# A change to a kernel

A Trainium2 kernel in raw Bass. Each change is traced through the code before it is run; then its result is given, and at the end why.

## The inputs

From the reference program:

~~~python
kernel_name = 'mk_xattn_ffn_d4_seqx_r8_9af2fc'
~~~

The reference program's inputs, by name, type and shape:

~~~text
x: float32 [16, 256, 128]
ctx_512: float32 [16, 1601, 64]
L0_xattn_Wk: float32 [128, 128]
L0_xattn_bk: float32 [128]
L0_xattn_Wq: float32 [128, 128]
L0_xattn_bq: float32 [128]
L0_xattn_Wv: float32 [128, 128]
L0_xattn_bv: float32 [128]
L0_xattn_Wck: float32 [64, 128]
L0_xattn_bck: float32 [128]
L0_xattn_Wcq: float32 [128, 128]
L0_xattn_bcq: float32 [128]
L0_xattn_Wcv: float32 [64, 128]
L0_xattn_bcv: float32 [128]
L0_xattn_Wp: float32 [128, 128]
L0_xattn_bp: float32 [128]
L0_ffn_hasher_w: float32 [32, 128]
L0_ffn_keys: float32 [32, 32]
L0_ffn_values_down: float32 [32, 128, 32]
L0_ffn_values_up: float32 [32, 32, 128]
L0_ffn_scale: float32 [1]
L1_xattn_Wq: float32 [128, 128]
L1_xattn_Wkv: float32 [256, 64]
L1_xattn_Wo: float32 [128, 128]
L1_ffn_w1: float32 [512, 128]
L1_ffn_conv_w: float32 [512, 1, 3]
L1_ffn_conv_b: float32 [512]
L1_ffn_w2: float32 [128, 512]
L2_xattn_ln1_g: float32 [128]
L2_xattn_ln1_b: float32 [128]
L2_xattn_ln2_g: float32 [128]
L2_xattn_ln2_b: float32 [128]
L2_xattn_a1_wq: float32 [16, 128, 32]
L2_xattn_a1_wk: float32 [16, 128, 32]
L2_xattn_a1_wv: float32 [16, 128, 32]
L2_xattn_a1_li1_w: float32 [512, 128]
L2_xattn_a1_li1_b: float32 [128]
L2_xattn_a1_lnx_g: float32 [128]
L2_xattn_a1_lnx_b: float32 [128]
L2_xattn_a1_lny_g: float32 [128]
L2_xattn_a1_lny_b: float32 [128]
L2_xattn_a1_ln3_g: float32 [128]
L2_xattn_a1_ln3_b: float32 [128]
L2_xattn_a1_li2_w: float32 [128, 512]
L2_xattn_a1_li2_b: float32 [512]
L2_xattn_a1_li3_w: float32 [512, 128]
L2_xattn_a1_li3_b: float32 [128]
L2_xattn_a2_wq: float32 [16, 128, 32]
L2_xattn_a2_wk: float32 [16, 64, 32]
L2_xattn_a2_wv: float32 [16, 64, 32]
L2_xattn_a2_li1_w: float32 [512, 128]
L2_xattn_a2_li1_b: float32 [128]
L2_xattn_a2_lnx_g: float32 [128]
L2_xattn_a2_lnx_b: float32 [128]
L2_xattn_a2_lny_g: float32 [64]
L2_xattn_a2_lny_b: float32 [64]
L2_xattn_a2_ln3_g: float32 [128]
L2_xattn_a2_ln3_b: float32 [128]
L2_xattn_a2_li2_w: float32 [128, 512]
L2_xattn_a2_li2_b: float32 [512]
L2_xattn_a2_li3_w: float32 [512, 128]
L2_xattn_a2_li3_b: float32 [128]
L2_ffn_Wg: float32 [8, 128]
L2_ffn_ln_scale: float32 [8, 128]
L2_ffn_ln_bias: float32 [8, 128]
L2_ffn_W1: float32 [8, 128, 32]
L2_ffn_b1: float32 [8, 32]
L2_ffn_W2: float32 [8, 32, 128]
L2_ffn_b2: float32 [8, 128]
L3_xattn_Wq: float32 [128, 128]
L3_xattn_bq: float32 [128]
L3_xattn_Wk: float32 [64, 128]
L3_xattn_bk: float32 [128]
L3_xattn_Wv: float32 [64, 128]
L3_xattn_bv: float32 [128]
L3_xattn_Wo: float32 [128, 128]
L3_xattn_bo: float32 [128]
L3_ffn_Wg: float32 [16, 128]
L3_ffn_We_gate: float32 [16, 64, 128]
L3_ffn_We_up: float32 [16, 64, 128]
L3_ffn_We_down: float32 [16, 128, 64]
L3_ffn_Ws_gate: float32 [256, 128]
L3_ffn_Ws_up: float32 [256, 128]
L3_ffn_Ws_down: float32 [128, 256]
L3_ffn_Wsg: float32 [1, 128]
~~~

## The kernel

This version passes the check below. Parts that the changes do not touch are left out, as marked.

~~~python
from contextlib import ExitStack
import concourse.bass as bass
from concourse import mybir
F32 = mybir.dt.float32
BF16 = mybir.dt.bfloat16
U32 = mybir.dt.uint32
ALU = mybir.AluOpType
ACT = mybir.ActivationFunctionType
AX = mybir.AxisListType
P = 128
BATCH, TOK, C, CC, NKEY = 16, 256, 128, 64, 1601
HEADS = 16
QUADS = HEADS // 4
QT = TOK // P
# ... lines 15 to 55 left out
class Mem:
    def __init__(self, nc, ctx, stage):
        self.nc, self.ctx, self.stage = nc, ctx, stage
    def __call__(self, name, shape, dt=F32):
        return self.ctx.enter_context(self.nc.sbuf_tensor(f"{self.stage}_{name}", shape, dt))
# ... lines 61 to 75 left out
def ln_stats(dve, S, L, tiles, rows=None):
    for t, x in enumerate(tiles):
        ins = dve.bn_stats(L.st[0:x.shape[0], t, :], x)
    L.chain(ins)
    for t, x in enumerate(tiles):
        ins = dve.bn_aggr(L.mv[0:x.shape[0], t, :], L.st[0:x.shape[0], t, :])
# ... lines 82 to 106 left out
class Source:
    def __init__(self, nk, mask, idx0, unit0, quad0):
        self.nk, self.mask = nk, mask
# ... lines 110 to 113 left out
    def unit(self, k):
        nc_ = len(self.chunks)
        return k // (4 * nc_), k // nc_ % 4, k % nc_
class Core:
    def __init__(self, G, sb, scale, bufs):
        self.S4, self.bank, self.ident = G.S4, G.bank, G.ident
        self.scale = scale
        self.probs = sb("probs", [P, bufs, 4 * TOK])
        self.unit_max = sb("unit_max", [P, QT, 4, 4])
        self.negmax = sb("negmax", [P, 2, QT, 4])
        self.negmax_row = sb("negmax_row", [4, 2, TOK], BF16)
PIECES = 4
class Ev:
# ... lines 127 to 133 stand in the diff
def plan8(sources):
    cross, own = sources[0], sources[1:]
    steps = [(s, g, t) for s in sources for g in range(QUADS) for t in range(s.T)]
    end = len(steps)
    total = BATCH * end
    at, units_at, taken = {}, {}, {}
    def put(n, place, kind, b, **k):
        e = Ev(kind, **k)
        e.batch = b
        at.setdefault((n // 2 * 2, place), []).append(e)
        return e
    def evac(n, place, e):
        done = put(n, place, "evac", e.batch)
# ... lines 147 to 150 left out
    def last(n, kind, b, **k):
# ... lines 152 to 154 left out
        taken[n] = kind
        e = put(n, "last", kind, b, **k)
        evac(n + 2, "late", e)
        return n
    for b in range(BATCH):
        base = b * end
        windows = [(cross, g, base + cross.T * (g - 1) - SPACE8, base + cross.T * g - SPACE8) for g in range(QUADS)]
        windows[0] = (cross, 0, base - SPACE8 - cross.T, base - SPACE8)
        free = base + cross.T * (QUADS - 1) - SPACE8
        for s in own:
            for g in range(QUADS):
                windows.append((s, g, free, free + s.T))
                free += s.T
# ... lines 168 to 174 stand in the diff
            put(n + 2, "late", "row", b, s=s, g=g)
    for b in range(BATCH):
        ahead, base = (b - 1) * end, b * end
        for c in range(len(cross.chunks)):
            first(ahead + 2 * c, "k_cross", b, c=c)
            put(ahead + 2 * c, "rest", "split", b, j=c)
        put(ahead, "rest", "ln_stats", b)
        put(ahead, "rest", "ln_rstd", b)
        put(ahead + 2, "rest", "ln_apply", b)
        n = last(ahead + 4, "x_turned", b)
        n = last(n + 2, "q", b)
        if own:
            n = last(n + 2, "k_own", b)
        put(n + 2, "rest", "split", b, j=len(cross.chunks))
        for part in range(3):
            put(n + 2, "rest", "write_k", b, part=part)
        for part in range(3):
            put(n + 2, "rest", "write_q", b, part=part)
        put(n + 2, "rest", "stack", b)
        for j in range((cross.T + 3) // 4):
            first(ahead + 10 + 2 * j, "v_cross", b, j=j)
        if own:
            last(ahead + 18, "v_own", b)
        done = base
        n = base
        for quad in range(QUADS * len(sources)):
            done += sources[quad // QUADS].T
            n = last(max(n + 2, done - done % 2 + 2 * (done % 2 == 0)), "quad_out", b, quad=quad)
        put(base + end, "rest", "x_res", b)
        n = last(n + 4, "heads_turned", b)
        last(n + 2, "proj", b)
    plan, gone = [], 0
    for n0 in range(-end, max(n for n, _ in at) + 2, 2):
# ... lines 208 to 225 stand in the diff
            upto = n0 + int(n0 < total and steps[n0 % end][2] == steps[n0 % end][0].T - 1)
            for i in range(gone, upto):
                s, g, t = steps[i % end]
                plan.append(Ev("pv", s=s, g=g, t=t, i=i))
                plan[-1].batch = i // end
            gone = max(gone, upto)
        plan += at.get((n0, "rest"), []) + at.get((n0, "last"), [])
    return plan
def schedule8(sources):
    cross = sources[0]
    plan = plan8(sources)
    turns, projected, n, u, q, masked, reduced = {}, {}, 0, 0, 0, 0, 0
    by_row = [0, 0]
    pv_of, taken, turned_at, masked_of, emptied = {}, {}, {}, {}, {}
    for e in plan:
        if e.kind == "pv":
# ... lines 242 to 244 left out
            e.masked = masked_of.get(e.i)
            e.emptied = emptied.get((e.batch - 1, quad))
            if e.t == e.s.T - 1:
                taken[e.batch, quad] = len(taken) + 1
        if e.kind == "unit":
            a = e.s.row_tile(e.k)
# ... lines 251 to 257 left out
        if e.kind in SIDE8:
            e.n = n
            n += 1
            if e.kind in ("k_cross", "q", "k_own"):
                projected[e.batch, e.c if e.kind == "k_cross" else len(cross.chunks)] = n
            if e.kind == "quad_out":
                e.taken = taken[e.batch, e.quad]
                emptied[e.batch, e.quad] = n
        if e.kind == "split":
            e.after = projected[e.batch, e.j]
        if e.kind == "turn":
            e.q = q
            turns[e.s, e.g, e.batch] = q
            turned_at[q] = n
            q += 1
        if e.kind == "row":
            e.q = turns[e.s, e.g, e.batch]
# ... lines 275 to 281 stand in the diff
            e.free = pv_of.get(e.i - BUFS8)
    for e in plan:
        if e.kind == "unit" and e.last:
            e.read = turned_at.get(e.q - 2)
        if e.kind == "stack":
            e.after_row = turns.get((cross, 2, e.batch - 1))
    return plan, q
class Source8(Source):
    def __init__(self, nk, mask):
        super().__init__(nk, mask, 0, 0, 0)
        self.full = nk // 512
        self.chunks = [(512 * c, min(512, nk - 512 * c)) for c in range((nk + 511) // 512)]
        self.NU = QT * 4
        self.UNITS = QT * 4 * self.full + 2
    def row_tile(self, k):
        return k % 2
    def unit8(self, k):
        if self.full and k >= QT * 4 * self.full:
            return None, None, k % 2, self.full
        j, rest = k // 2 % 2, k // 4
        return rest % QT, j, k % 2, rest // QT
def attention8(nc, G, stage, x_in, x_out, w, with_self):
    sources = [Source8(NKEY, None)] + [Source8(TOK, "causal")] * with_self
    ns = len(sources)
    cross = sources[0]
    KW = sum(s.nk for s in sources)
    k_col = [sum(s.nk for s in sources[:i]) for i in range(ns)]
    q_col = [KW + i * TOK for i in range(ns)]
    W = KW + ns * TOK
    n_quads = QUADS * ns
    n_pieces = len(cross.chunks) + 1
    tail_keys = NKEY - 512 * cross.full
    stack_dram = nc.dram_tensor(f"{stage}_stack_dram", [SLOTS, P, W], BF16, kind="Internal").ap()
    with ExitStack() as ctx:
# ... lines 316 to 319 left out
        ctxT = [sb(f"ctxT{p}", [CC, NKEY]) for p in range(2)]
# ... lines 321 to 325 left out
        stack = [sb(f"stack{p}", [P, HEADS // 2, W], BF16) for p in range(2)]
# ... lines 327 to 344 left out
        score_bank = [G.S4[:, 0, 0, :], G.S4[:, 0, 1, :], G.S4[:, 1, 0, :]]
        max_bank = [G.S4[:, 1, 1, :], G.bank[2][:, :], G.bank[3][:, :]]
        out_bank, side_bank = G.bank[0], G.bank[1]
        S = Sems(nc, ctx, stage, ["ones_in", "ahead_in", "x_res_in", "ln_done", "side_ps", "side_done", "part0", "left",
                                  "part1", "part2", "parts_out", "stacked_first", "stacked_rest", "max_in0", "max_in1", "max_scores0", "max_scores1",
                                  "max_taken", "max_rows", "scores0", "scores1", "probs", "masked", "pv", "heads_out",
# ... lines 351 to 361 left out
        with nc.Block() as block:
# ... lines 363 to 372 left out
            def _(dve):
# ... lines 374 to 383 left out
                for held in stack:
                    dve.memset(held[:, :, KW:W], 0.0)
        def rows(a, depth):
            return slice(64 * a, 64 * a + depth)
        def keys_of(s, qt, c):
            c0, n = s.chunks[c]
            return (c0, min(n, (qt + 1) * P)) if s.mask else (c0, n)
        def first_query(s, t):
            return t * P if s.mask else 0
        def rows_in(turn):
            return 16 * (turn // 2 + 1)
        def piece(j):
            return slice(*cross.chunks[j][0:1], sum(cross.chunks[j])) if j < n_pieces - 1 else slice(NKEY, W)
        def idx(e):
            return sources.index(e.s)
        def quad_of(e):
            return idx(e) * QUADS + e.g
        def is_tail(e):
            return e.s is cross and e.s.unit8(e.k)[0] is None
# ... lines 403 to 417 left out
        plan, n_turns = schedule8(sources)
        steps_in = sum(s.T for s in sources) * QUADS
        outs = SLOTS * (2 + with_self)
        def program_sync(sp):
            for held in stack:
                for a in range(2):
                    sp.dma_start(held[64 * a + 48:64 * a + 64, :, 0:KW],
                                 ones_k[:, :].rearrange("p (j n) -> p j n", j=1).to_broadcast([16, HEADS // 2, KW])
                                 ).then_inc(S["ones_in"], 16)
            for e in plan:
# ... lines 428 to 431 left out
                if e.kind == "write_k":
                    sp.wait_ge(S[f"part{e.part}"], n_pieces * (made + 1) - 1)
                    if e.part == 0 and made >= 1:
                        sp.wait_ge(S["stacked_first"], 32 * made)
                        sp.wait_ge(S["stacked_rest"], 96 * made)
                    for slot in range(SLOTS):
                        if K_PART[slot] == e.part:
                            sp.dma_start(stack_dram[slot][:, 0:NKEY], parts[:, e.part, 0:NKEY]).then_inc(S["parts_out"], 16)
                if e.kind == "write_q":
                    sp.wait_ge(S[f"part{e.part}"], n_pieces * (made + 1))
                    for slot in range(SLOTS):
                        if Q_PART[slot] == e.part:
                            sp.dma_start(stack_dram[slot][:, KW:W], parts[:, e.part, KW:W]).then_inc(S["parts_out"], 16)
                        if with_self and K_PART[slot] == e.part:
                            sp.dma_start(stack_dram[slot][:, NKEY:KW], parts[:, e.part, NKEY:KW]).then_inc(S["parts_out"], 16)
                    if e.part == 2 and ahead < BATCH:
                        sp.dma_start(ctxT[to][:, :], G.ctxT[ahead]).then_inc(S["ahead_in"], 16)
                        sp.dma_start(x_sb[to][:, :, :], x_in[ahead].rearrange("(t p) c -> p t c", p=P)).then_inc(S["ahead_in"], 16)
                if e.kind == "stack":
                    sp.wait_ge(S["parts_out"], 16 * outs * (made + 1))
                    if made >= 2:
                        sp.wait_ge(S["probs"], 2 * steps_in * (made - 1))
                    for g in range(QUADS):
                        if g == QUADS // 2 and e.after_row is not None:
                            sp.wait_ge(S[f"max_in{e.after_row % 2}"], rows_in(e.after_row))
                        for a in range(2):
                            sp.dma_start(stack[p][64 * a:64 * a + 48, 2 * g:2 * g + 2, :],
                                         stack_dram.rearrange("s (d j a) n -> a (s d) j n", j=8, a=2)[a][:, 2 * g:2 * g + 2, :]
                                         ).then_inc(S["stacked_rest" if g else "stacked_first"], 16)
                if e.kind == "proj":
                    sp.wait_ge(S["side_done"], e.n + 1)
                    sp.dma_start(x_out[e.batch].rearrange("(t p) c -> p t c", p=P), res[:, :, :]).then_inc(S["x_out"], 16)
            for k in range(2):
                sp.wait_ge(S[f"max_in{k}"], rows_in(n_turns - 1 - (n_turns - 1 - k) % 2))
# ... lines 466 to 511 stand in the diff
                    if e.s.mask:
                        pe.wait_ge(S["masked"], e.masked)
                    else:
                        pe.wait_ge(S["probs"], 2 * e.i + 2)
                    if e.t == 0 and e.taken >= 1:
                        pe.wait_ge(S["heads_out"], e.taken)
                    q0 = first_query(e.s, e.t)
                    for h in range(4):
                        o = (h % 2 * 2 + h // 2) * TOK
                        ins = pe.matmul(out_bank[32 * h:32 * h + V8, q0:TOK], v[0:n, e.t, 4 * e.g + h, :],
                                        A.probs[0:n, held, o + q0:o + TOK], start=(e.t == 0), stop=(e.t == e.s.T - 1),
                                        skip_group_check=True)
                    ins.then_inc(S["pv"], 1)
                if e.kind in SIDE8:
                    if e.n >= 1:
                        pe.wait_ge(S["side_done"], e.n)
                    if e.kind == "turn":
                        pe.wait_ge(S["max_rows"], e.q + 1)
                        for qt in range(QT):
                            ins = pe.transpose(side_bank[0:4, qt * P:(qt + 1) * P], A.negmax[:, e.q % 2, qt, :], A.ident[:, :])
                    if e.kind == "k_cross":
                        if made >= 1:
                            pe.wait_ge(S["ahead_in"], 32 * made)
                        c0, n = cross.chunks[e.c]
                        ins = pe.matmul(side_bank[:, 0:n], wk[0][:, :], ctxT[b][:, c0:c0 + n], start=True, stop=True)
                    if e.kind == "v_cross":
                        for t in range(4 * e.j, min(4 * e.j + 4, cross.T)):
                            k0, n = cross.tiles[t]
                            ins = pe.matmul(side_bank[0:n, t % 4 * P:(t % 4 + 1) * P], ctxT[b][:, k0:k0 + n], wv[0][:, :],
# ... lines 541 to 567 left out
        def program_act(act):
            for e in plan:
                p, made = e.batch % 2, e.batch
                if e.kind == "row":
                    act.wait_ge(S["side_done"], e.after)
                    c0 = q_col[idx(e)]
                    act.dma_start(stack[p][63:P:64, 2 * e.g:2 * e.g + 2, c0:c0 + TOK],
                                  A.negmax_row[0:4, e.q % 2, :]).then_inc(S[f"max_in{e.q % 2}"], 16)
                if e.kind == "exp":
                    n, b, a = e.s.tiles[e.t][1], e.i % BUFS8, e.part
                    if e.free and a == 0:
                        act.wait_ge(S["pv"], e.free)
                    q0 = first_query(e.s, e.t)
                    act.wait_ge(S[f"scores{a}"], e.i + 1)
                    act.activation(by_pair(A.probs[0:n, b, a * 512:(a + 1) * 512])[:, :, q0:TOK],
                                   by_pair(score_bank[(2 * e.i + a) % 3][0:n, :])[:, :, q0:TOK],
                                   ACT.Exp, scale=A.scale).then_inc(S["probs"], 1)
# ... lines 585 to 589 left out
                if e.kind == "evac" and e.job.kind not in ("quad_out", "proj"):
                    e = e.job
                    act.wait_ge(S["side_ps"], e.n + 1)
                    if e.kind == "turn":
# ... lines 594 to 611 left out
                    if e.kind == "q":
                        for i in range(ns):
                            ins = act.activation(qk[:, q_col[i]:q_col[i] + TOK], side_bank[:, i * TOK:(i + 1) * TOK],
                                                 ACT.Identity, bias=bq[i][:, 0:1])
                    if e.kind == "k_own":
                        ins = act.activation(qk[:, NKEY:KW], side_bank[:, 0:TOK], ACT.Identity, bias=bk[1][:, 0:1])
# ... lines 618 to 622 left out
        def program_dve(dve):
            chain = Chain(dve, S["dve_own"])
            for e in plan:
                p, made = e.batch % 2, e.batch
                if e.kind == "unit":
                    qt, j, a, c = e.s.unit8(e.k)
                    bank = max_bank[e.u % 3]
                    dve.wait_ge(S[f"max_scores{a}"], e.of_row + 1)
                    if is_tail(e):
                        ins = dve.tensor_reduce(unit_max[:, e.g % 2, :, 2 * a:2 * a + 2, c],
                                                bank[:, 0:4 * tail_keys].rearrange("p (t j n) -> p t j n", t=QT, j=2), AX.X, ALU.max)
                    elif e.s.mask == "causal":
                        n = keys_of(e.s, qt, c)[1]
                        if e.u >= 2:
                            dve.wait_ge(S["max_taken"], e.u - 1)
                        ins = dve.tensor_tensor_reduce(junk[:, e.u % 2, 0:n], bank[:, 0:n], G.past[:, qt, 0:n], 1.0, -3.0e38,
                                                       ALU.add, ALU.max, unit_max[:, e.g % 2, qt, 2 * a + j, c:c + 1])
                    else:
                        ins = dve.tensor_reduce(unit_max[:, e.g % 2, qt, 2 * a + j, c:c + 1], bank[:, 0:e.s.chunks[c][1]], AX.X, ALU.max)
                    ins.then_inc(S["max_taken"], 1)
                    if e.last:
                        dve.wait_ge(S["max_taken"], e.u + 1)
# ... lines 645 to 678 left out
                if e.kind == "evac" and e.job.kind == "proj":
                    e = e.job
                    dve.wait_ge(S["x_res_in"], 16 * (made + 1))
                    if made >= 1:
                        dve.wait_ge(S["x_out"], 16 * made)
                    for t in range(QT):
                        ins = dve.tensor_tensor(x_res[:, t, :], x_res[:, t, :], W_sb["b_out"][:, :], ALU.add)
                    chain(ins)
                    dve.wait_ge(S["side_ps"], e.n + 1)
                    ins = dve.tensor_tensor(res[:, :, :].rearrange("p t c -> p (t c)"), side_bank[:, 0:TOK],
                                            x_res[:, :, :].rearrange("p t c -> p (t c)"), ALU.add)
                    ins.then_inc(S["side_done"], 1)
            S.end_iteration(dve, "dve")
# ... lines 692 to 698 stand in the diff
                        pool.wait_ge(S["probs"], 2 * i + 2)
                        q0 = first_query(s, e.t)
                        some = A.probs[0:n, b, :].rearrange("p (h q) -> p h q", q=TOK)[:, :, q0:q0 + P]
                        pool.affine_select(out=some, in_=some, pattern=[[0, 4], [1, P]], compare_op=ALU.is_ge, fill=0.0,
                                           base=q0 - k0, channel_multiplier=-1).then_inc(S["masked"], 1)
                        pool.wait_ge(S["masked"], e.masked)
                if e.kind == "ln_rstd":
                    ln_rstd(pool, S, L, made, QT)
                    pool.wait_ge(S["ln_rstd"], made + 1)
                if e.kind == "split" and made >= 1:
                    split(pool, e)
            S.end_iteration(pool, "pool")
        with nc.Block() as block:
# ... lines 712 to 732 left out
SIDE32 = ("turn", "qk", "q", "k", "v", "ctx", "x_turned", "proj")
# ... lines 734 to 747 left out
def segment32(s, cur):
    with_tail, with_core, with_next, with_ahead = cur >= 1, 0 <= cur < BATCH, 0 <= cur + 1 < BATCH, cur + 2 < BATCH
    steps = [(g, j) for g in range(QUADS) for j in range(len(s.pairs))]
    n_steps, per_quad = len(steps), len(s.pairs)
    at, units_at = {}, {}
    def put(i, slot, kind, **k):
        at.setdefault((i, slot), []).append(Ev(kind, **k))
    def prepare(i, slot, nxt, kind, **k):
        ahead = i < 0
        if with_next if nxt or ahead else with_core:
            i += n_steps * ahead
            where, key = (units_at, i) if kind == "unit" else (at, (i, slot))
            where.setdefault(key, []).append(Ev(kind, nxt=nxt or ahead, **k))
    if s.own:
# ... lines 762 to 765 left out
        for g in range(QUADS):
            step, late = (g + 1) % QUADS, g == QUADS - 1
            prepare(step, 2, not late, "qk", g=g)
            step, late = (g + 2) % QUADS, g >= QUADS - 2
            for k in range(s.NU):
                prepare(step, 0, not late, "unit", g=g, k=k, part=max(k - 1, 0), r=int(k == s.NU - 1))
            prepare((g + 3) % QUADS, 0, g == 0, "turn", g=g)
# ... lines 773 to 775 left out
    else:
# ... lines 777 to 786 left out
        for quad in range(1, QUADS + 1):
# ... lines 788 to 791 left out
            for rel, places in PAIRS32:
                for part, first in places:
                    for k in (first, first + 1):
                        prepare(base + rel, 0, nxt, "unit", g=g, k=k, part=part, r=int(k == PAIRS32[-1][1][-1][1] + 1))
            prepare(base + 6, 1, nxt, "turn", g=g)
# ... lines 797 to 799 left out
    plan, zero = [Ev("begin")], cur * n_steps
    last = max([n_steps - 1] * with_core + [LAG32 - 1] * with_tail + [i for i, _ in at] + list(units_at))
    for i in range(last + 1):
        units, k = units_at.get(i, []), i - LAG32
        if with_core and i < n_steps:
            plan.append(Ev("scores", s=s, g=steps[i][0], j=steps[i][1], i=zero + i))
        by_part = [[e for e in units if e.part == part] for part in range(3)]
        if not s.own and by_part[0] and not any(e.kind in SIDE32 for e in at.get((i - 1, 2), []) + at.get((i, 0), [])):
            by_part[0][0].lent = True
        plan += at.get((i, 0), []) + by_part[0]
        pv = with_core and 0 <= k < n_steps - LAG32 or with_tail and -LAG32 <= k < 0
        if pv:
            plan.append(Ev("pv", s=s, g=steps[k][0], j=steps[k][1], i=zero + k))
        plan += by_part[1] + at.get((i, 1), [])
        if pv:
            plan.append(Ev("sums", s=s, g=steps[k][0], j=steps[k][1], i=zero + k))
            if steps[k][1] == per_quad - 1:
                plan.append(Ev("take", g=steps[k][0], i=zero + k))
                norm = [Ev("norm", g=steps[k][0], i=zero + k)]
# ... lines 819 to 823 left out
        if with_core and i < n_steps:
            plan.append(Ev("mix", s=s, g=steps[i][0], j=steps[i][1], i=zero + i))
        plan += at.get((i, 2), [])
    for e in plan:
        e.cur = cur
        e.batch = cur
        if e.kind in AHEAD32 and not (s.own and e.kind == "x_turned"):
# ... lines 831 to 835 left out
        elif e.kind in ("pv", "sums", "take", "norm"):
            e.batch = e.i // n_steps
    return plan
def schedule32(s):
    plan = [e for cur in range(-2, BATCH + 1) for e in segment32(s, cur)]
    n = u = casts = takes = 0
    used, uses = [0, 0, 0], [0, 0, 0]
    side, cast, rows, summed, added = {}, {}, {}, {}, {}
    for e in plan:
        if e.kind == "begin":
            e.after = side.get(("x_turned" if s.own else "ctx", 0, e.cur + 1))
        if e.kind == "ln4":
            e.after = side.get(("x_turned", 0, e.batch - 1))
        if e.kind in SIDE32:
# ... lines 850 to 853 left out
        if e.kind == "unit" or not s.own and (e.kind == "k" or e.kind == "v" and 2 * e.j + 1 < s.T):
            e.bank = 2 if e.lent else int(used[1] < used[0])
            e.given, e.jobs, e.free = used[e.bank], n, None
            uses[e.bank] += 1
            e.use = uses[e.bank]
            e.u = u
            u += 1
            used[e.bank] = u
        if e.kind in ("q", "k"):
# ... lines 863 to 866 left out
        if e.kind == "unit":
            h, qt, c = s.unit32(e.k)
# ... lines 869 to 872 left out
            if e.last:
                rows[e.g, e.batch] = len(rows) + 1
        if e.kind == "turn":
            e.rows = rows[e.g, e.batch]
        if e.kind == "scores":
            e.turn = side["turn", e.g, e.batch] if e.j == 0 else None
            e.free = summed.get(e.i - BUFS32)
        if e.kind == "mix":
            e.free = summed.get(e.i - ADDS32)
# ... lines 882 to 885 left out
        if e.kind == "sums":
            summed[e.i] = len(summed) + 1
            e.added = added.get(e.i)
# ... lines 889 to 891 left out
        if e.kind in ("take", "norm"):
            e.takes = takes
    return plan
def heads32(nc, G, stage, x_in, x1_out, x_out, w, own):
    nk, cy = (TOK, C) if own else (NKEY, CC)
    s = Source32(nk, own)
    T = s.T
    sets = 2 if own else 1
    scale = D32 ** -0.5
    tail_keys = nk - 512 * s.full
    with ExitStack() as ctx:
# ... lines 903 to 920 left out
        probs = sb("probs", [P, BUFS32, 4, 2, TOK])
# ... lines 922 to 932 left out
        score_bank = [G.S4[:, h // 2, h % 2, :] for h in range(4)]
        out_bank, side_bank, max_bank = G.bank[0], G.bank[1], G.bank[2:4] + G.bank[1:2]
        n_tiles = T + QT
        ln_piece = [range(n_tiles * j // LN_PIECES, n_tiles * (j + 1) // LN_PIECES) for j in range(LN_PIECES)]
        S = Sems(nc, ctx, stage, ["x_in", "ctx_in", "ahead_in0", "ahead_in1", "x_res_in", "x1", "x1_out", "ln_stats", "ln_done", "side_ps",
                                  "side_done", "cast", "max_scores0", "max_scores1", "max_scores2", "max_taken", "max_rows", "scores0",
                                  "scores1", "scores2", "scores3", "probs", "added", "kept", "sums", "heads_out", "normed",
# ... lines 940 to 953 left out
        def rows(h):
            return slice(D32 * h, D32 * h + D32)
# ... lines 956 to 977 left out
        plan = schedule32(s)
# ... lines 979 to 1004 left out
        def program_pe(pe):
            for e in plan:
                if e.kind == "unit":
                    h, qt, c = s.unit32(e.k)
                    bank = max_bank[e.bank]
                    if e.cast:
                        pe.wait_ge(S["side_done" if own else "cast"], e.cast)
                    if e.given:
                        pe.wait_ge(S["max_taken"], e.given)
                    if e.lent and e.jobs:
                        pe.wait_ge(S["side_done"], e.jobs)
                    q, k = q_of(qk_b, e), k_of(qk_b, e)
                    c0, n = s.chunks[c]
                    if qt is None:
                        for t in range(QT):
                            ins = pe.matmul(bank[:, t * n:(t + 1) * n], q[rows(h), t * P:(t + 1) * P], k[rows(h), c0:c0 + n],
                                            start=True, stop=True)
                    else:
                        ins = pe.matmul(bank[:, 0:n], q[rows(h), qt * P:(qt + 1) * P], k[rows(h), c0:c0 + n],
                                        start=True, stop=True)
                    ins.then_inc(S[f"max_scores{e.bank}"], 1)
                if e.kind == "scores":
                    if e.i >= 1:
                        pe.wait_ge(S["probs"], 4 * e.i)
                    if e.turn:
                        pe.wait_ge(S["side_done"], e.turn)
                    q, k, row = q_of(qk_f, e), k_of(qk_f, e), negmax_row[:, of_set(e), e.g, :]
                    for m, t, k0, n in tiles_of(e):
                        for h in range(4):
                            pe.matmul(score_bank[h][0:n, m * TOK:(m + 1) * TOK], k[rows(h), k0:k0 + n], q[rows(h), :],
                                      start=True, stop=False, skip_group_check=True)
                        for h in range(4):
                            ins = pe.matmul(score_bank[h][0:n, m * TOK:(m + 1) * TOK], ones_b[D32 * h:D32 * h + 1, 0:n],
                                            row[D32 * h:D32 * h + 1, :], start=False, stop=True, skip_group_check=True)
                            if t == s.pairs[e.j][1] - 1:
                                ins.then_inc(S[f"scores{h}"], 1)
                if e.kind == "pv":
                    b = e.i % BUFS32
                    v = v_sb[:, e.batch % 2, :, :]
                    pe.wait_ge(S["probs"], 4 * e.i + 4)
# ... lines 1045 to 1048 left out
                    for m, t, k0, n in tiles_of(e):
                        opens = e.j == 0 and m == 0
                        for h in range(4):
                            cols = slice((4 * e.g + h) * D32, (4 * e.g + h + 1) * D32)
                            out = out_bank[rows(h), :]
                            if own:
                                if m:
                                    pe.matmul(out[:, 0:P], v[0:n, t, cols], probs[0:n, b, h, m, 0:P], start=False, stop=False,
# ... lines 1057 to 1059 left out
                            else:
                                pe.matmul(out[:, 0:TOK], v[0:n, t, cols], probs[0:n, b, h, m, :], start=opens, stop=False,
                                          skip_group_check=True)
                if e.kind == "sums":
# ... lines 1064 to 1067 left out
                    for h in range(4):
                        both = added[0:n, e.i % ADDS32, h, :] if t1 - t0 == 2 else probs[0:n, e.i % BUFS32, h, 0, :]
                        ins = pe.matmul(out_bank[rows(h), TOK:2 * TOK], ones[0:n, :], both, start=False,
                                        stop=e.j == len(s.pairs) - 1, skip_group_check=True)
                    ins.then_inc(S["sums"], 1)
                if e.kind in SIDE32:
                    if e.n >= 1:
                        pe.wait_ge(S["side_done"], e.n)
                    if e.back:
                        pe.wait_ge(S["max_taken"], e.back)
                    cols = slice(e.g * P, (e.g + 1) * P)
                    m = e.batch % 2
                    if e.kind == "turn":
                        pe.wait_ge(S["max_rows"], e.rows)
# ... lines 1082 to 1088 left out
                    if e.kind == "k":
                        if e.given:
                            pe.wait_ge(S["max_taken"], e.given)
                        c0, n = k_cols(e, 0)
                        pe.matmul(side_bank[:, 0:n], W_sb["wk"][0:CC, cols], yT[m][0:CC, c0:c0 + n], start=True,
                                  stop=True).then_inc(S["side_ps"], 1)
                        c0, n = k_cols(e, 1)
                        pe.matmul(max_bank[e.bank][:, 0:n], W_sb["wk"][CC:2 * CC, cols], yT[m][CC:2 * CC, c0:c0 + n], start=True,
                                  stop=True).then_inc(S[f"max_scores{e.bank}"], 1)
                    if e.kind == "v" and own:
                        k0, n = s.tiles[e.j]
                        ins = pe.matmul(side_bank[0:n, :], yT[m][:, k0:k0 + n], W_sb["wv"][:, :], start=True, stop=True)
                    if e.kind == "v" and not own:
# ... lines 1102 to 1104 left out
                        if 2 * e.j + 1 < T:
                            if e.given:
                                pe.wait_ge(S["max_taken"], e.given)
                            pe.matmul(max_bank[e.bank][:, :], yT[m][CC:2 * CC, e.j * P:(e.j + 1) * P], W_sb["wv"][CC:2 * CC, :],
                                      start=True, stop=True).then_inc(S[f"max_scores{e.bank}"], 1)
# ... lines 1110 to 1131 left out
        def program_act(act):
            for e in plan:
                if e.kind == "scores":
# ... lines 1135 to 1138 left out
                    for h in range(4):
                        act.wait_ge(S[f"scores{h}"], e.i + 1)
                        act.activation(probs[0:n, b, h, 0:m, :].rearrange("p m q -> p (m q)"), score_bank[h][0:n, 0:m * TOK],
                                       ACT.Exp, scale=scale).then_inc(S["probs"], 1)
# ... lines 1143 to 1155 left out
                if e.kind in SIDE32 and e.kind != "proj" and not (own and e.kind == "turn"):
                    act.wait_ge(S["side_ps"], e.n + 1)
                    m = e.batch % 2
                    if e.kind == "turn":
# ... lines 1160 to 1190 left out
        def program_dve(dve):
# ... lines 1192 to 1207 left out
            for e in plan:
                b, p = e.batch, e.batch % 2
                if e.kind == "unit":
                    h, qt, c = s.unit32(e.k)
                    n, bank = s.chunks[c][1], max_bank[e.bank]
                    dve.wait_ge(S[f"max_scores{e.bank}"], e.use)
                    if qt is None:
                        ins = dve.tensor_reduce(unit_max[:, e.g % 2, :, h, c], bank[:, 0:QT * n].rearrange("p (t n) -> p t n", t=QT),
                                                AX.X, ALU.max)
                    else:
                        ins = dve.tensor_reduce(unit_max[:, e.g % 2, qt, h, c:c + 1], bank[:, 0:n], AX.X, ALU.max)
                    ins.then_inc(S["max_taken"], 1)
                    if e.last:
                        dve.wait_ge(S["max_taken"], e.u + 1)
                        dve.tensor_reduce(negmax[:, e.g % 2, :, 0:P:D32], unit_max[:, e.g % 2, :, :, 0:len(s.chunks)], AX.X,
                                          ALU.max, negate=True).then_inc(S["max_rows"], 1)
                if e.kind == "k":
                    n = k_cols(e, 1)[1]
                    dve.wait_ge(S[f"max_scores{e.bank}"], e.use)
                    dve.tensor_copy(k_tiles(e, 1), max_bank[e.bank][:, 0:n].rearrange("p (j n) -> p j n", n=P)
                                    ).then_inc(S["max_taken"], 1)
                if e.kind == "v" and not own and 2 * e.j + 1 < T:
                    dve.wait_ge(S[f"max_scores{e.bank}"], e.use)
                    dve.tensor_copy(v_sb[:, p, 2 * e.j + 1, :], max_bank[e.bank][:, :]).then_inc(S["max_taken"], 1)
                if e.kind == "turn" and own:
# ... lines 1233 to 1288 left out
        def program_pool(pool):
            for e in plan:
                if e.kind == "mix" and s.pairs[e.j][1] - s.pairs[e.j][0] == 2:
                    b = e.i % BUFS32
                    pool.wait_ge(S["probs"], 4 * e.i + 4)
                    if own:
                        for k in range(2):
                            pool.affine_select(out=kept[:, b, k, :, :], in_=probs[:, b, :, k, k * P:(k + 1) * P],
# ... lines 1297 to 1300 left out
                    pool.tensor_tensor(added[:, e.i % ADDS32, :, :], probs[:, b, :, 0, :], probs[:, b, :, 1, :],
# ... lines 1302 to 1316 left out
                if e.kind == "k":
                    c0, c1 = 1024 * e.c, min(1024 * e.c + 1024, nk)
                    pool.wait_ge(S["side_done"], e.n + 1)
                    pool.wait_ge(S["max_taken"], e.u + 1)
                    pool.tensor_copy(k_of(qk_b, e)[:, c0:c1], k_of(qk_f, e)[:, c0:c1]).then_inc(S["cast"], 1)
# ... lines 1322 to 1340 left out
class Banks:
    def __init__(self, G):
        self.all = [G.S4[:, a, c, :] for a in range(2) for c in range(2)] + [b[:, :] for b in G.bank]
def flat(t):
    return t.rearrange("p t c -> p (t c)")
def transpose_tiles(pe, bank, tiles, ident):
    for t, tile in enumerate(tiles):
        ins = pe.transpose(bank[0:tile.shape[1], t * P:(t + 1) * P], tile, ident[:, :])
    return ins
MLP_EVENTS = [(-5, "ln"), (-4, "apply"), (-3, "base"), (-2, "turn"), (-2, "turned")]
MLP_LAST = [(6, "ln_out"), (7, "apply_out")]
def mlp_plan(kh, last_ln):
    slots = {}
    for i in range(FSTEPS):
        for k in range(kh):
            slots.setdefault(i * kh + k, []).append(("hidden", i, k))
    for i in range(FSTEPS):
        for k in range(kh):
            slots.setdefault(i * kh + k + 2, []).append(("down", i, k))
        slots[i * kh + kh + 1].append(("out", i, 0))
    for i in range(FSTEPS):
        for pos, event in MLP_EVENTS + MLP_LAST * last_ln:
            slots.setdefault(i * kh + pos, []).append((event, i, 0))
    return [e for n in sorted(slots) for e in slots[n]]
def mlp32(nc, G, stage, xo_in, skip_in, add_in, out, w, last_ln):
    KH = w["li2_w"].shape[1] // P
    AHEAD = 3
    with ExitStack() as ctx:
# ... lines 1369 to 1377 left out
        S = Sems(nc, ctx, stage, [f"{n}_in{j}" for n in ("xo", "skip", "add") for j in range(AHEAD)]
                 + ["xn", "xnT_ps", "nT", "h_ps", "h", "down", "base", "total", "res", "x_out0", "x_out1", "dve_own", "pool_own",
                    "out_var", "out_eps", "out_rstd"] + LN_SEMS)
# ... lines 1381 to 1385 left out
        plan = mlp_plan(KH, last_ln)
# ... lines 1387 to 1390 left out
        with nc.Block() as block:
# ... lines 1392 to 1411 left out
            def _(pe):
                for event, i, k in plan:
                    kk = i * KH + k
                    if event == "turn":
# ... lines 1416 to 1522 left out
EXPERT_EVENTS = {
    "hash": [(-3, "ln"), (-2, "apply"), (0, "turn"), (0, "turned"), (1, "hash"), (1, "hashed"), (2, "logits"), (2, "pick"),
             (3, "exp"), (4, "gates"), (4, "parts"), (6, "gates_turn"), (6, "gates_turned")],
    "shared": [(-2, "ln"), (-1, "apply"), (0, "turn"), (0, "turned"), (1, "logits"), (1, "pick"), (2, "exp"), (3, "gates"),
               (3, "parts"), (5, "gates_turn"), (5, "gates_turned")],
    "top1": [(-2, "ln"), (-1, "apply"), (-1, "ln_again"), (0, "apply_again"), (0, "turn"), (0, "turned"), (1, "logits"),
# ... lines 1529 to 1531 left out
def expert_plan(kind, nh):
    slots = {}
    start = EXPERT_START[kind]
    for i in range(FSTEPS):
        for k in range(nh):
            slots.setdefault(i * nh + start + k, []).append(("hidden", i, k))
    for i in range(FSTEPS):
        for k in range(nh):
            n = i * nh + start + k + DOWN_AFTER
            slots.setdefault(n, []).append(("down", i, k))
            if k == nh - 1:
                slots[n].append(("out", i, 0))
    for i in range(FSTEPS):
        for pos, event in EXPERT_EVENTS[kind]:
            slots.setdefault(i * nh + pos, []).append((event, i, 0))
    return [e for n in sorted(slots) for e in slots[n]]
def experts(nc, G, stage, x_in, out, w, kind):
    K_TOP = {"hash": 4, "top1": 1, "shared": 2}[kind]
    E = {"hash": 32, "top1": 8, "shared": 16}[kind]
    EG = E + (kind == "shared")
# ... lines 1552 to 1555 left out
    with ExitStack() as ctx:
# ... lines 1557 to 1583 left out
        S = Sems(nc, ctx, stage, ["x_in0", "x_in1", "x_in2", "x_in3", "z", "xh", "xz", "zT_ps", "zT", "xhT_ps", "xhT", "hash_ps",
                                  "hash", "logits_ps", "logits", "best", "weight", "gates", "parts", "gT_ps", "gT", "up_ps",
                                  "act", "h", "down", "res", "x_out0", "x_out1", "dve_own", "pool_own"] + LN_SEMS)
# ... lines 1587 to 1612 left out
        plan = expert_plan(kind, NH)
# ... lines 1614 to 1621 left out
        with nc.Block() as block:
# ... lines 1623 to 1635 left out
            def _(pe):
                for event, i, k in plan:
# ... lines 1638 to 1664 left out
                    if event == "turn":
# ... lines 1666 to 1701 left out
            def _(act):
                for event, i, k in plan:
# ... lines 1704 to 1725 left out
                    if event == "exp":
# ... lines 1727 to 1827 left out
            def _(pool):
                chain = Chain(pool, S["pool_own"])
                for event, i, k in plan:
# ... lines 1831 to 1836 left out
                    if event == "parts":
# ... lines 1838 to 1840 left out
                        part = [gate_parts[:, :, j * EG:(j + 1) * EG] for j in range(3)]
                        chain(pool.tensor_copy(part[0], gates[:, :, :]))
                        chain(pool.tensor_tensor(rest[:, :, :], gates[:, :, :], part[0], ALU.subtract))
                        chain(pool.tensor_copy(part[1], rest[:, :, :]))
                        chain(pool.tensor_tensor(rest[:, :, :], rest[:, :, :], part[1], ALU.subtract))
                        pool.tensor_copy(part[2], rest[:, :, :]).then_inc(S["parts"], 1)
                S.end_iteration(pool, "pool")
ROUND = 1.5 * 2.0 ** 23
BIT_EVENTS = [(-6, "ln"), (-5, "apply"), (-4, "range"), (-3, "quantise"), (-2, "turn"), (-2, "turned"), (4, "steps"), (10, "out")]
def bit_plan():
    slots = {}
    for i in range(FSTEPS):
        for t in range(FT):
            slots.setdefault(i * FT + t, []).append(("conv", i, t))
    for i in range(FSTEPS):
        for t in range(FT):
            slots.setdefault(i * FT + t + 1, []).append(("top", i, t))
    for i in range(FSTEPS):
        for pos, event in BIT_EVENTS:
            slots.setdefault(i * FT + pos, []).append((event, i, 0))
        for t in range(FT):
            slots.setdefault(i * FT + 5 + t, []).append(("round", i, t))
            slots.setdefault(i * FT + 6 + t, []).append(("back", i, t))
            slots.setdefault(i * FT + 7 + t, []).append(("down", i, t))
    order = ("conv", "round", "back", "down", "turn", "turned", "top", "ln", "apply", "range", "quantise", "steps", "out")
    return [e for n in sorted(slots) for e in sorted(slots[n], key=lambda e: order.index(e[0]))]
def bit_ffn(nc, G, stage, x_in, out, w):
# ... lines 1868 to 1870 left out
    PER_B = TOK // P
    AHEAD = 5
    with ExitStack() as ctx:
# ... lines 1874 to 1878 left out
        top, unit, per = (sb(n, [P, FT, 1]) for n in ("top", "unit", "per"))
# ... lines 1880 to 1897 left out
        S = Sems(nc, ctx, stage, [f"x_in{j}" for j in range(AHEAD)]
                 + ["z", "zq", "zT_ps", "zT", "cv_ps", "s", "top", "units", "whole", "q", "qT_ps", "qT", "y_ps", "res", "x_out0",
# ... lines 1900 to 1964 left out
        plan = bit_plan()
        def wide(v):
            return v[:, :, :].to_broadcast([P, FT, C])
        with nc.Block() as block:
# ... lines 1969 to 1981 left out
            def _(pe):
                for event, i, t in plan:
                    n = i * FT + t
                    if event == "turn":
# ... lines 1986 to 1989 left out
                    if event == "conv":
# ... lines 1991 to 1994 left out
                        bank = banks[2 + n % 4]
                        pe.matmul(bank, ones_b[:, :], bias_row[:, :], start=True, stop=False)
                        for j in range(3):
                            at = t % PER_B * P + j
                            ins = pe.matmul(bank, zT[i % 2][:, t // PER_B, at:at + P], tap[j][:, :], start=False, stop=(j == 2))
# ... lines 2000 to 2044 left out
            def _(dve):
                chain = Chain(dve, S["dve_own"])
                for event, i, t in plan:
# ... lines 2048 to 2065 left out
                    if event == "range":
# ... lines 2067 to 2071 left out
                        chain(dve.reciprocal(unit[:, :, :], top[:, :, :]))
                        chain(dve.tensor_scalar(unit[:, :, :], unit[:, :, :], 127.0, None, ALU.mult))
                        chain(dve.reciprocal(per[:, :, :], unit[:, :, :]))
                    if event == "quantise":
                        m = z[i % 2][:, :, :]
                        chain(dve.tensor_tensor(m, m, wide(unit), ALU.mult))
# ... lines 2078 to 2082 left out
                    if event == "top":
                        dve.wait_ge(S["s"], n + 1)
                        if t == 0 and i >= 1:
                            dve.wait_ge(S["units"], i)
                        dve.tensor_reduce(s_top[:, t, :], s[i % 2][:, t, :], AX.X, ALU.max,
                                          apply_absolute_value=True).then_inc(S["top"], 1)
                    if event == "steps":
# ... lines 2090 to 2098 left out
                        dve.tensor_scalar(s_per[i % 2][:, :, :], s_step[:, :, :], wper[:, 1:2], None, ALU.mult).then_inc(S["units"], 1)
# ... lines 2100 to 2103 left out
                    if event == "out":
                        dve.wait_ge(S["y_ps"], (i + 1) * FT)
                        dve.wait_ge(S["units"], i + 1)
# ... lines 2107 to 2138 left out
def program(nc, d, out):
    with ExitStack() as ctx:
        G = Globals()
        G.S4 = ctx.enter_context(nc.psum_tensor("scores_ps", [P, 2, 2, 512], F32))
        G.bank = [ctx.enter_context(nc.psum_tensor(f"bank{i}", [P, 512], F32)) for i in range(4)]
# ... lines 2144 to 2153 left out
def layout(i):
# ... lines 2155 to 2183 left out
    for stage, pre in (("own_", "L2_xattn_a1_"), ("cross_", "L2_xattn_a2_")):
# ... lines 2185 to 2187 left out
        for part in range(3):
            o[32 * part:32 * part + 32] = i[pre + "li1_w"].reshape(HEADS, 32, C).transpose(1, 0, 2)
# ... lines 2190 to 2239 left out
~~~

## The check

Each version is built for the chip and then run in the instruction-level simulator with its race detector on. The run must end, and the outputs must be finite and agree with the reference within bounds. A version can fail by a data race, a semaphore race, a deadlock, NaN or inf, wrong values, a read of memory that it has not written, or a refusal by the build. The simulator fills memory that was never written with NaN and refuses most reads of bytes that still belong to an earlier tile.

## Change 1, to the kernel above

~~~diff
--- before.py
+++ after.py
@@ -127,7 +127,7 @@
     def __init__(self, kind, s=None, g=0, t=0, i=0, k=0, nxt=False, job=None, src=0, j=0, c=0, part=0, quad=0, r=0):
         self.kind, self.s, self.g, self.t, self.i, self.k, self.nxt = kind, s, g, t, i, k, nxt
         self.job, self.src, self.j, self.c, self.part, self.quad, self.r = job, src, j, c, part, quad, r
-        self.lent = False
+        self.lent = self.woven = False
 SPACE8 = 6
 BUFS8 = 4
 SIDE8 = ("turn", "k_cross", "v_cross", "x_turned", "q", "k_own", "v_own", "quad_out", "heads_turned", "proj")
@@ -168,7 +168,7 @@
         for s, g, start, stop in windows:
             n_units = cross.UNITS if s is cross else s.NU
             for k in range(n_units):
-                e = Ev("unit", s=s, g=g, k=k, r=int(k == n_units - 1))
+                e = Ev("unit", s=s, g=g, k=k ^ 1, r=int(k == n_units - 1))
                 e.batch = b
                 units_at.setdefault(start + k * (stop - start) // n_units, []).append(e)
             n = last(stop, "turn", b, s=s, g=g)
@@ -208,18 +208,20 @@
         core = 0 <= n0 < total
         for half in range(2):
             n = n0 + half
-            if core:
-                s, g, t = steps[n % end]
-                halves = [Ev("exp", s=s, g=g, t=t, i=n, part=a) for a in range(2)]
-                plan.append(Ev("scores", s=s, g=g, t=t, i=n))
-                plan[-1].batch = halves[0].batch = halves[1].batch = n // end
-            plan += units_at.get(n, [])
-            if core:
-                plan.append(halves[0])
-            if half == 0:
-                plan += at.get((n0, "late"), [])
-            if core:
-                plan.append(halves[1])
+            units = units_at.get(n, [])
+            for a in range(2):
+                mine = units[a * len(units) // 2:(a + 1) * len(units) // 2]
+                if core:
+                    s, g, t = steps[n % end]
+                    plan += [Ev("scores", s=s, g=g, t=t, i=n, part=a), Ev("exp", s=s, g=g, t=t, i=n, part=a)]
+                    plan[-2].batch = plan[-1].batch = n // end
+                    plan[-2].beside = None
+                    if mine and mine[0].s.row_tile(mine[0].k) != a:
+                        plan[-2].beside = mine[0]
+                        mine[0].woven = True
+                plan += mine
+                if half == 0 and a == 0:
+                    plan += at.get((n0, "late"), [])
             if half == 0:
                 plan += at.get((n0, "first"), [])
         if 0 <= n0 <= total:
@@ -275,7 +277,7 @@
             e.after = turned_at[e.q]
         if e.kind == "scores":
             e.turn = turns[e.s, e.g, e.batch] if e.t == 0 else None
-            if e.s.mask:
+            if e.s.mask and e.part == 1:
                 masked += 1
                 e.masked = masked_of[e.i] = masked
         if e.kind == "exp":
@@ -466,46 +468,49 @@
             sp.wait_ge(S["x_out"], 16 * BATCH)
             S.next_iteration(sp)
         def program_pe(pe):
+            def unit(e):
+                if e.u == 0:
+                    pe.wait_ge(S["ones_in"], 64)
+                if e.k == 1:
+                    pe.wait_ge(S["stacked_rest" if e.g else "stacked_first"], (96 if e.g else 32) * (e.batch + 1))
+                if e.u >= 3:
+                    pe.wait_ge(S["max_taken"], e.u - 2)
+                qt, j, a, c = e.s.unit8(e.k)
+                bank, c0 = max_bank[e.u % 3], q_col[idx(e)]
+                if is_tail(e):
+                    for t in range(QT):
+                        for j in range(2):
+                            o = (2 * t + j) * tail_keys
+                            ins = pe.matmul(bank[:, o:o + tail_keys],
+                                            stack[e.batch % 2][rows(a, 63), 2 * e.g + j, c0 + t * P:c0 + (t + 1) * P],
+                                            stack[e.batch % 2][rows(a, 63), 2 * e.g + j, NKEY - tail_keys:NKEY],
+                                            start=True, stop=True)
+                else:
+                    k0, n = keys_of(e.s, qt, c)
+                    k0 += k_col[idx(e)]
+                    ins = pe.matmul(bank[:, 0:n], stack[e.batch % 2][rows(a, 63), 2 * e.g + j, c0 + qt * P:c0 + (qt + 1) * P],
+                                    stack[e.batch % 2][rows(a, 63), 2 * e.g + j, k0:k0 + n], start=True, stop=True)
+                ins.then_inc(S[f"max_scores{a}"], 1)
             for e in plan:
                 b, made = e.batch % 2, e.batch
-                if e.kind == "unit":
-                    if e.u == 0:
-                        pe.wait_ge(S["ones_in"], 64)
-                    if e.k == 0:
-                        pe.wait_ge(S["stacked_rest" if e.g else "stacked_first"], (96 if e.g else 32) * (e.batch + 1))
-                    if e.u >= 3:
-                        pe.wait_ge(S["max_taken"], e.u - 2)
-                    qt, j, a, c = e.s.unit8(e.k)
-                    bank, c0 = max_bank[e.u % 3], q_col[idx(e)]
-                    if is_tail(e):
-                        for t in range(QT):
-                            for j in range(2):
-                                o = (2 * t + j) * tail_keys
-                                ins = pe.matmul(bank[:, o:o + tail_keys],
-                                                stack[b][rows(a, 63), 2 * e.g + j, c0 + t * P:c0 + (t + 1) * P],
-                                                stack[b][rows(a, 63), 2 * e.g + j, NKEY - tail_keys:NKEY],
-                                                start=True, stop=True)
-                    else:
-                        k0, n = keys_of(e.s, qt, c)
-                        k0 += k_col[idx(e)]
-                        ins = pe.matmul(bank[:, 0:n], stack[b][rows(a, 63), 2 * e.g + j, c0 + qt * P:c0 + (qt + 1) * P],
-                                        stack[b][rows(a, 63), 2 * e.g + j, k0:k0 + n], start=True, stop=True)
-                    ins.then_inc(S[f"max_scores{a}"], 1)
+                if e.kind == "unit" and not e.woven:
+                    unit(e)
                 if e.kind == "scores":
                     k0, n = e.s.tiles[e.t]
                     k0 += k_col[idx(e)]
-                    if e.i >= 1:
-                        pe.wait_ge(S["probs"], 2 * e.i - 1)
-                    if e.turn is not None:
+                    a = e.part
+                    if 2 * e.i + a >= 3:
+                        pe.wait_ge(S["probs"], 2 * e.i + a - 2)
+                    if e.turn is not None and a == 0:
                         pe.wait_ge(S[f"max_in{e.turn % 2}"], rows_in(e.turn))
                     q0, c0 = first_query(e.s, e.t), q_col[idx(e)]
                     for j in range(2):
-                        for a in range(2):
-                            ins = pe.matmul(score_bank[(2 * e.i + a) % 3][0:n, j * TOK + q0:(j + 1) * TOK],
-                                            stack[b][rows(a, 64), 2 * e.g + j, k0:k0 + n],
-                                            stack[b][rows(a, 64), 2 * e.g + j, c0 + q0:c0 + TOK], start=True, stop=True)
-                            if j == 1:
-                                ins.then_inc(S[f"scores{a}"], 1)
+                        ins = pe.matmul(score_bank[(2 * e.i + a) % 3][0:n, j * TOK + q0:(j + 1) * TOK],
+                                        stack[b][rows(a, 64), 2 * e.g + j, k0:k0 + n],
+                                        stack[b][rows(a, 64), 2 * e.g + j, c0 + q0:c0 + TOK], start=True, stop=True)
+                        if j == 0 and e.beside:
+                            unit(e.beside)
+                    ins.then_inc(S[f"scores{a}"], 1)
                 if e.kind == "pv":
                     n, held = e.s.tiles[e.t][1], e.i % BUFS8
                     v = v_sb[b][idx(e)]
@@ -692,7 +697,7 @@
         def program_pool(pool):
             for e in plan:
                 made = e.batch
-                if e.kind == "scores":
+                if e.kind == "scores" and e.part == 1:
                     s, b, i = e.s, e.i % BUFS8, e.i
                     k0, n = s.tiles[e.t]
                     if s.mask:
~~~

### Trace

1. The diff, hunk by hunk.
- `Ev.__init__`: adds `woven = False` beside `lent`.
- `plan8` windows: a unit's `k` becomes `k ^ 1`, with `r` still on the last position.
- `plan8` step loop: one `scores` event per step becomes two (`part` 0 and 1), each followed by its `exp`. The step's units are split into two halves. `beside` and `woven` are set, and "late" events move to after half 0.
- `schedule8`: `masked` counts only at part 1.
- `program_pe`: the unit code becomes `unit(e)`. The stacked wait moves from `e.k == 0` to `e.k == 1`. The probs wait becomes per part, the scores matmuls are split by row tile, and a unit may sit between j=0 and j=1. Semaphores touched: `ones_in`, `probs`, `max_in*`, `scores*`, `max_scores*`, `max_taken`, `stacked_*`.
- `program_pool`: acts only on part 1.

2. Permutation. NKEY=1601 gives `full`=3, so UNITS = 2\*4\*3+2 = 26, and own NU = 8. Both are even, so `k ^ 1` stays in range. Cross order is 1,0,3,2,…,25,24. `unit8(25)` and `unit8(24)` both give the tail, with a=1 and a=0. Every (qt, j, a, c) cell of `unit_max` is still written once. Would the closing reduce come too early? `r` marks position 25 (k=24). The lines that derive `e.last` are left out; the `r` argument keeps the same position as before.

3. Is the stacked wait still on the first unit of a quad? Position 0 now carries k=1, at `start + 0`, and units are appended in position order. `if e.k == 1` therefore meets the first unit: 32\*(batch+1) for g=0, 96\*(batch+1) otherwise. Own windows also begin with k=1. `ones_in` is tied to `e.u == 0`, which is a plan-order count. Nothing reads `stack` ahead of these waits.

4. Splitting the list. `a * len(units) // 2` with len 2 gives [0:1] and [1:2]. With len 3 it gives [0:1] and [1:3], with len 4 [0:2] and [2:4], and with len 0 nothing. All units are placed once. For a cross step with units 1,0: half 0 holds k=1 (tile 1 ≠ 0, woven) and half 1 holds k=0 (tile 0 ≠ 1, woven). An own window puts 8 units in 2 steps: 1,0 | 3,2. In half 0, k=1 is woven and k=0 follows plainly. In half 1, k=3 has tile 1 == a, so it is not woven. Outside `core` nothing is woven, so `not e.woven` issues it as usual.

5. Does weaving change unit order on the PE? The woven unit is always `mine[0]`. Its `scores` event comes after every unit of the previous half and before `mine[1:]`. Unit order on the PE thus equals plan order, on which `e.u` is counted. The lines that set `of_row` are partly left out, but the count is by row tile in this same loop. DVE's `max_scores{a} >= of_row + 1` and PE's `max_taken >= e.u - 2` keep their meaning. For u=3, bank 0 was last used by u=0, and `max_taken` ≥ 1 is right.

6. Score banks. With m = 2i+a, the bank is m % 3 and its earlier user is m-3. ACT has completed exps 0..m-3 once `probs` = m-2. The code waits `2 * e.i + a - 2` when `2 * e.i + a >= 3`. First trips: m=0,1,2 have no wait and three distinct banks; m=3 (i=1, a=1) waits 1; m=4 waits 2; m=11 waits 9. Exps are still issued part 0 then part 1, and ScalarE's queue is strict FIFO. The bank is free in each case.

7. Can `scores{a}` be raised early? The increment follows the j loop, on `ins`. `unit` is a nested function, so its `ins`, `j` and `a` are not those of the caller. `ins` is therefore the j=1 scores matmul. One increment per step per row tile matches `act.wait_ge(S[f"scores{a}"], e.i + 1)`. MATMULs complete in program order, so the j=0 half has landed too.

8. Is there a PSUM conflict from the woven pair? Scores write `S4[0,0]`, `S4[0,1]` or `S4[1,0]`; units write `S4[1,1]`, bank 2 or bank 3. The Trainium skill's PSUM page makes two row tiles of one tiling mode writing one bank and quadrant at the same time an error, but these are always different banks. In a score bank, j=0 and j=1 both use row tile a. Each has `start=True, stop=True`: the second start clears only bits, and neither half is accumulated into later, so the data of columns 0:256 stays.

9. Turn wait. `e.turn is not None and a == 0` drops the wait for part 1. Both parts carry the same turn, and part 0 is earlier on the PE queue, so its wait has already held up everything behind it. A woven unit reads `rows(a, 63)`, which leaves out rows 63 and 127 that the row DMA writes.

10. Masks. `masked` goes up once per masked step, at part 1, and `masked_of[e.i]` is set before the later `pv`. Pool acts once per step and waits `probs >= 2 * i + 2`. With the condition missing from `schedule8` its count would double; both sides have it. The first own step gives masked=1 in both places. The exp that Pool waits for is the next plan event, and no printed exp wait is on Pool.

11. "late" events. Before: scores, units, exp0, late, exp1. Now: scores0, exp0, mine0, late, scores1, exp1, mine1. ACT's order is unchanged. DVE now runs evacuations ahead of mine1; these wait on side jobs that stand earlier in the plan. PE issues nothing for `evac` or `row`. Side numbers `e.n` keep their order.

12. Deadlock through a woven unit. It moves before the second half of its own scores, hence before exp (i,a). Could its waits need that exp? `max_taken` u-2 concerns unit u-3, which is earlier in the plan. `stacked_first` for batch b is waited at base-19; its DMAs need `probs` of batch b-2 only. `stacked_rest` is waited at base-6 and needs the row of cross quad 2 of batch b-1, whose turn stops at ahead+20, well before ahead+end-6 (end is 52 or 60). Neither depends on exp (i,a), so there is no cycle.

13. Exp buffers. `e.free = pv_of.get(e.i - BUFS8)`: pv for i-4 is in the plan by the end of the previous pair. ACT waits at part 0, and part 1 follows it in the queue.

14. Dropped implied orders. The old scores waited `probs` 2i-1 before any unit of the step; now that level is reached only at part 1. Units touch neither `A.probs` nor score banks, and `pv` has its own `probs` or `masked` wait. Reuse of `stack` still hangs on all exps of batch b-2, whose scores follow that batch's units on the PE. `beside` is set on every attention8 scores event before `e.beside` is read; the 32-wide heads use their own PE program.

15. Weighing. No fault was found in the printed lines. The riskiest new access is part 0 of a step writing bank 2i % 3 under a smaller `probs` wait; `pe.wait_ge(S["probs"], 2 * e.i + a - 2)` closes it. The remaining doubt lies in the unseen derivation of `e.last` and `of_row`. The version is expected to pass.

Verdict before the run: it passes the check (chance of passing: 88 in 100).

### Result

The version passed the check. It also gave the right result on a Trainium2 chip.

## Why change 1 passed

A near version failed with a data race:

~~~text
RaceCondition: Single-core race (core 0)
READ(a0_stack0) without proper synchronization with prior op WRITE(a0_stack0) that updates a0_stacked_first to 32, but this READ only waited on a0_stacked_first >= 0. The prior op is SDMA packets on HWDGE queue of SP (qSPDynamicHW) engines 0,1,2,3,4,5,6,7,8,9,10,11,12,13,14,15 (#44 on engine 0).
Prior Instruction I-199 :  SP DMACopy out=[dt.bfloat16@a0_stack0_set+1212928:[[18952, 48], [2369, 2], [1, 2369]]] in=[dt.bfloat16@a0_stack_dram_set+2369:[[37904, 48], [4738, 2], [1, 2369]]] queue=qSPDynamicHW mode=Copy oob_is_err=True cce_op=AluOpType.bypass single_packet=False ant_dge_precooked=True  update:S[a0_stacked_first]+=16
[cut]
~~~

From that version to this one:

~~~diff
--- before.py
+++ after.py
@@ -472,5 +472,5 @@
                 if e.u == 0:
                     pe.wait_ge(S["ones_in"], 64)
-                if e.k == 0:
+                if e.k == 1:
                     pe.wait_ge(S["stacked_rest" if e.g else "stacked_first"], (96 if e.g else 32) * (e.batch + 1))
                 if e.u >= 3:
~~~

The easiest break is the first unit of a quad. With `k=k ^ 1` the units come as 1, 0, 3, 2, and so on, so the first matmuls to read `stack` belong to k=1. `unit(e)` waits for the stack DMAs only under `if e.k == 1:`, which is that first unit. For g=0 it waits `stacked_first` at 32\*(batch+1), both 16-increments of the two DMAs; for other quads it waits `stacked_rest` at 96\*(batch+1). Later units follow on the same PE queue.

The near version kept `if e.k == 0:`, the second unit, so k=1 went ahead unguarded. Its message says so: a read of `a0_stack0` "only waited on a0_stacked_first >= 0", against I-199, which brings the semaphore to 32. I-199 writes at offset 1212928 = 64\*18952, from partition 64 on, 48 partitions. That is the a=1 half, and k=1 has row tile 1. The reader is cut from the message; likely it is the k=1 unit matmul of batch 0, quad 0. The deciding rule comes from the code and the message: the wait must sit on the first reader in the new order. The old order protected `e.k == 0` because k=0 then came first.

The split scores also hold: `2 * e.i + a - 2` frees the bank used three exps earlier.

The trace in hindsight. The forecast was right. Step 3 decided it: k=1 stands at position 0 and carries the stack wait, and the near version's race is what that step rules out. Step 6 closes the score banks; recounted, m=3 waits 1, m=4 waits 2 and m=11 waits 9.

One step has false words. Step 12: "its DMAs need `probs` of batch b-2 only"; the code also waits `S["parts_out"]` at `16 * outs * (made + 1)` for every stack. Its conclusion stands, since the run ended.

Steps 2 and 5 rested on left-out lines for `e.last` and `of_row`, as step 15 admitted. The pass settles both doubts for this version in the simulator, and the chip run gave the right result too.

To carry over. When a change permutes the order of work items, find every wait keyed on an item's index and check that it still sits on the first item issued that reads the guarded buffer.
